# A change to a kernel

A Trainium2 kernel in raw Bass. Each change is traced through the code before it is run; then its result is given, and at the end why.

## The inputs

From the reference program:

~~~python
kernel_name = 'mk_adaln_d1_jaxref_r4_c55e5d'
_drawn_inputs = setup_inputs
def setup_inputs(seed: int=0):
    np.random.seed(seed)
    _w = jnp.asarray
    def _L0_attn_setup():
        import jax, jax.numpy as jnp
        import numpy as np
        B, T = (4, 512)
        D_MODEL = 256
        N_HEADS = 8
        HEAD_DIM = 64
        KV_LRANK = 64
        def _orthogonalize_per_head(w):
            chunks = w.reshape(N_HEADS, HEAD_DIM, D_MODEL)
            def ns(m):
                A = m @ m.T
                Bm = 1.5 * jnp.eye(HEAD_DIM, dtype=m.dtype) - 0.5 * A
                return Bm @ m
            return jax.vmap(ns)(chunks).reshape(w.shape)
        key = jax.random.key(seed)
        ks = jax.random.split(key, 6)
        def lin(k, out_dim, in_dim):
            bound = 1.0 / np.sqrt(in_dim)
            return jax.random.uniform(k, (out_dim, in_dim), jnp.float32, -bound, bound)
        Wq = _orthogonalize_per_head(lin(ks[0], N_HEADS * HEAD_DIM, D_MODEL))
        return {'x': jax.random.normal(ks[1], (B, T, D_MODEL), jnp.float32), 'Wq': Wq, 'Wkv_down': lin(ks[2], KV_LRANK, D_MODEL), 'Wk_up': lin(ks[3], N_HEADS * HEAD_DIM, KV_LRANK), 'Wv_up': lin(ks[4], N_HEADS * HEAD_DIM, KV_LRANK), 'Wo': lin(ks[5], D_MODEL, N_HEADS * HEAD_DIM)}
    _L0_attn_in = _L0_attn_setup()
    def _L0_ffn_setup():
        import jax, jax.numpy as jnp
        import numpy as np
        R = 64
        key = jax.random.key(seed)
        k1, k2, k3 = jax.random.split(key, 3)
        B, S, D_IN, D_OUT = (8, 1024, 256, 256)
        x = jax.random.normal(k1, (B, S, D_IN), dtype=jnp.float32)
        weight = jax.random.normal(k2, (D_OUT, D_IN), dtype=jnp.float32) * (1.0 / np.sqrt(D_IN))
        disha = jax.random.normal(k3, (R, D_OUT), dtype=jnp.float32) * 0.01
        return {'x': x, 'weight': weight, 'disha': disha}
    _L0_ffn_in = _L0_ffn_setup()
    _L0_c = _w((lambda *s: np.random.randn(*s).astype(np.float32) * 0.05)(16, 256))
    _L0_wmod = _w((lambda *s: np.random.randn(*s).astype(np.float32) * 0.05)(256, 6 * 256) * 256 ** (-0.5))
    _d = {'L0_attn_x': _L0_attn_in['x'], 'L0_attn_Wq': _L0_attn_in['Wq'], 'L0_attn_Wkv_down': _L0_attn_in['Wkv_down'], 'L0_attn_Wk_up': _L0_attn_in['Wk_up'], 'L0_attn_Wv_up': _L0_attn_in['Wv_up'], 'L0_attn_Wo': _L0_attn_in['Wo'], 'L0_ffn_weight': _L0_ffn_in['weight'], 'L0_ffn_disha': _L0_ffn_in['disha'], 'L0_c': _L0_c, 'L0_wmod': _L0_wmod}
    _x0 = _d['L0_attn_x']
    _d['L0_attn_x'] = jax.random.normal(jax.random.fold_in(jax.random.key(seed), 1), (16, 1024, 256), dtype=_x0.dtype)
    del _x0
    return _d
def setup_inputs(seed=0):
    import zlib
    import numpy as np
    out = dict(_drawn_inputs(seed))
    spreads = {}
    factors = {'L0_attn_Wq': 8.0,
     'L0_attn_Wkv_down': 8.0,
     'L0_attn_Wk_up': 8.0,
     'L0_attn_Wv_up': 8.0,
     'L0_attn_Wo': 8.0,
     'L0_ffn_weight': 5.997,
     'L0_ffn_disha': 37.496}
    for name, (base, spread) in spreads.items():
        noise = np.random.default_rng([zlib.crc32(name.encode()), seed]).standard_normal(out[name].shape)
        drawn = base * np.exp(spread * noise) if base else spread * noise
        out[name] = jnp.asarray(drawn.astype(out[name].dtype))
    for name, factor in factors.items():
        out[name] = (out[name] * factor).astype(out[name].dtype)
    return out
~~~

## The kernel

This version passes the check below. Parts that the changes do not touch are left out, as marked.

~~~python
from contextlib import ExitStack
import concourse.bass as bass
from concourse import mybir
P = 128
ALU = mybir.AluOpType
ACT = mybir.ActivationFunctionType
AX_X = mybir.AxisListType.X
F32 = mybir.dt.float32
F32R = mybir.dt.float32r
B, T, D = 16, 1024, 256
H, HD, R = 8, 64, 64
PAIRS = H // 2
HALF = T // 2
NT = T // P
NF = D // P
STEPS = H * NT
SCALE = float(HD) ** -0.5
EPS = 1e-5
GATE_FLOOR = 0.25
CHUNKS = 4
CT = NT // CHUNKS
RING = 4
ADDS = NT - 1
CUTS = 4
MAX_LAG = 28
STATS_STEPS = (2, 2, 3, 4, 8, 8, 9, 9)
APPLY_STEPS = (6, 10)
def step_of(kind, i):
    return {
        "norm_t": (11, 13, 14, 15)[i % 4],
        "latent": 14 + 2 * i,
        "values_t": 21 + i,
        "query": NT * (i + 2) + 2,
        "max_row": STEPS - 4 + NT * i,
        "denominator": NT * (i + 1) + 2,
        "out_proj": 25 + NT * i,
        "norm2_t": 30 + NT * i,
        "ffn": 32 + NT * i,
    }[kind]
LAST = {
# ... lines 41 to 44 left out
BANK_A = {"norm_t": (2 * NF, 1), "values_t": (2, 1), "max_row": (H, 1), "denominator": (H, 0), "norm2_t": (CHUNKS, -1)}
BANK_B = {"latent": (2, 1), "query": (2 * PAIRS, 1), "out_proj": (CHUNKS, -1), "ffn": (CHUNKS, -1)}
class Count:
    def __init__(self, i, per, base):
        self.i, self.per, self.base = i, per, base
    def __add__(self, k):
        if isinstance(k, Count):
            return Count(self.i, self.per + k.per, self.base + k.base)
        return Count(self.i, self.per, self.base + k)
    def __sub__(self, k):
        return self + -k
    def __mul__(self, k):
        return Count(self.i, self.per * k, self.base * k)
    __radd__, __rmul__ = __add__, __mul__
    def value(self):
        return self.i * self.per + self.base
def value(n):
    return n.value() if isinstance(n, Count) else n
class Slot:
    def __init__(self, c, par, has_n=True, has_c=True, has_o=True):
        self.c, self.n, self.o = c, c + 1, c - 1
        self.par = par
        self.has_n, self.has_c, self.has_o = has_n, has_c, has_o
        self.lists = [self._pieces(x) for x in (BANK_A, BANK_B)]
    def _batch(self, which):
        return {1: (self.n, self.has_n), 0: (self.c, self.has_c), -1: (self.o, self.has_o)}[which]
    def step(self, kind, i):
        if kind in LAST and not self.has_c:
            return LAST[kind][i]
        return step_of(kind, i)
    def _pieces(self, bank):
        found = []
        for rank, (kind, (count, which)) in enumerate(bank.items()):
            for i in range(count):
                s = self.step(kind, i)
                w = which
                if s >= STEPS:
                    s, w = s - STEPS, which - 1
                batch, there = self._batch(w)
                if there:
                    found.append((s, rank, kind, i, w))
        return sorted(found)
    def at(self, s):
        return [(kind, i, bank, self._batch(w)[0], w) for bank, pieces in enumerate(self.lists)
                for (t, _, kind, i, w) in pieces if t == s]
    def before(self, bank):
        if isinstance(self.c, int):
            return sum(len(flagged(c).lists[bank]) for c in range(-1, self.c))
        return (self.c - 1) * len(self.lists[bank]) + flagged(1).before(bank)
    def through(self, bank, kind, i):
        names = [(k, j) for (_, _, k, j, _) in self.lists[bank]]
        return self.before(bank) + names.index((kind, i))
    def max_bank(self, m, ps_max, ps_scores):
        return ps_scores if not self.has_c and self.has_n and m % 2 else ps_max
    def max_item(self, s):
        if s >= MAX_LAG:
            return (self.n, s - MAX_LAG) if self.has_n else None
        return (self.c, STEPS - MAX_LAG + s) if self.has_c else None
def flagged(c):
    return Slot(c, c % 2, has_n=c + 1 < B, has_c=0 <= c < B, has_o=c > 0)
def first(z):
    return isinstance(z.n, int) and z.n == 0
def run_slots(eng, body):
    body(flagged(-1))
    body(flagged(0))
    with eng.Fori(0, (B - 2) // 2) as i:
        for u in range(2):
            body(Slot(Count(i, 2, 1 + u), (1 + u) % 2))
    body(flagged(B - 1))
    body(flagged(B))
def need(eng, sem, count):
    if isinstance(count, Count):
        assert count.base > 0, "a wait inside the loop is against zero at first"
    if isinstance(count, Count) or count > 0:
        eng.wait_ge(sem, value(count))
def need_alone(eng, sem, count):
    need(eng, sem, count)
    eng.nop(nofuse=True)
def adaln_block(nc, x, wq, wkv_down, wk_up, wv_up, wo, weight, disha, c, wmod, out):
    gates_dram = nc.dram_tensor("gates_scratch", [B, 2 * D], F32, kind="Internal").ap()
    with ExitStack() as ctx:
        def sb(name, shape, dt=F32):
            return ctx.enter_context(nc.sbuf_tensor(name, shape, dt))
        def psum(name, shape):
            return ctx.enter_context(nc.psum_tensor(name, shape, F32))
        def sem(name):
            return ctx.enter_context(nc.semaphore(name))
# ... lines 132 to 135 left out
        ps_a, ps_b = ps_side
        ps_score = [ps_scores[:, i * HALF:(i + 1) * HALF] for i in range(2)]
        ident = sb("ident", [P, P])
        ones_cols = sb("ones_cols", [P, R])
        ones_row = sb("ones_row", [NT, P], F32R)
        minus_half = sb("minus_half", [P, NT])
        w_query = sb("w_query", [P, NF, H * R])
        w_latent = sb("w_latent", [P, NF, P])
        w_out = sb("w_out", [P, PAIRS, D])
        w_ffn = sb("w_ffn", [P, NF, D])
        mod_cols = sb("mod_cols", [P, B, 8])
# ... lines 147 to 149 left out
        mod1 = sb("mod1", [P, 4])
        mod2 = sb("mod2", [P, 4])
        x_in = sb("x_in", [P, NT, D])
        stats1 = sb("stats1", [P, NT, 6])
        moments1 = sb("moments1", [P, NT, 2])
        rstd1 = sb("rstd1", [P, 3, NT])
        h_t = sb("h_t", [P, NF, T])
        latent_t = x_in[:, 0:NT // 2, :].rearrange("p t d -> p (t d)")
        key_hi = [sb(f"key_hi{i}", [P, T], F32R) for i in range(2)]
        key_lo = [sb(f"key_lo{i}", [P, T], F32R) for i in range(2)]
        values = [sb(f"values{i}", [P, NT, R]) for i in range(2)]
        query = sb("query", [P, H, T], F32R)
        query_m = sb("query_m", [P, 2, T], F32R)
        neg_max = sb("neg_max", [P, STEPS])
        max_row = [sb(f"max_row{i}", [NT, P], F32R) for i in range(2)]
        probs = sb("probs", [P, RING, T])
        prob_sum = [sb(f"prob_sum{i}", [P, T]) for i in range(2)]
        prob_total = sb("prob_total", [P, HALF])
        recip = sb("recip", [P, HALF])
        mixed_raw = sb("mixed_raw", [P, HALF])
        mixed = [sb(f"mixed{i}", [P, PAIRS, T]) for i in range(2)]
        x_res = [sb(f"x_res{i}", [P, CT, D]) for i in range(CHUNKS)]
# ... lines 172 to 186 left out
        s_c = stage[1][:, 2560:2560 + NF * B].rearrange("p (k b) -> p k b", k=NF)
        s_silu = stage[1][:, 2592:2592 + 3 * NF * B].rearrange("p (j k b) -> p j k b", j=3, k=NF)
        s_wo_t = stage[1][:, 2688:3712].rearrange("p (k n) -> p k n", k=PAIRS)
        s_gate = [m[0:B, :, :] for m in x_mid]
        wmod_loaded = sem("wmod_loaded")
        qk_loaded = sem("qk_loaded")
        out_weights_loaded = sem("out_weights_loaded")
# ... lines 194 to 199 left out
        fold_a_kept = sem("fold_a_kept")
# ... lines 201 to 215 left out
        a_full, b_full = full
        a_drained = sem("a_drained")
        b_drained = sem("b_drained")
        query_hi_done = sem("query_hi_done")
        key_hi_done = sem("key_hi_done")
        adds_done = sem("adds_done")
        heads_done = sem("heads_done")
        heads_kept = sem("heads_kept")
        recips_done = sem("recips_done")
        head_mixed = sem("head_mixed")
        stats1_steps = sem("stats1_steps")
        rstd1_steps = sem("rstd1_steps")
        x_normed = sem("x_normed")
# ... lines 229 to 237 left out
        def _(sp):
            for k in range(NF):
                sp.dma_start(s_c[:, k, :], c[:, k * P:(k + 1) * P].rearrange("b p -> p b"),
                             allow_slow_non_contiguous=True).then_inc(c_loaded, 16)
            sp.dma_start(s_wq, wq.rearrange("(k p) n -> p k n", p=P)).then_inc(qk_loaded, 16)
            sp.dma_start(s_wk, wk_up.rearrange("(k p) n -> p k n", p=P)).then_inc(qk_loaded, 16)
# ... lines 244 to 253 left out
            def slot(z):
                for s in range(STEPS):
                    if s == 0 and z.has_n:
                        if not first(z):
                            need_alone(sp, a_full, z.before(0))
                            sp.dma_start(x_in[:, :, :], x_v[value(z.n)]).then_inc(x_loaded, 16)
                        else:
                            sp.wait_ge(gate_steps, 3 + CHUNKS)
                            for g in range(CHUNKS):
                                j, cols = g // 2, slice(g % 2 * P, (g % 2 + 1) * P)
                                sp.dma_start(gates_dram[:, g * P:(g + 1) * P], s_gate[g][:, j, cols]).then_inc(out_stored[g], 16)
                            for g in range(CHUNKS):
                                sp.wait_ge(out_stored[g], 16)
                    if s == 1 and z.has_o:
                        need_alone(sp, b_drained, z.before(1))
                        sp.dma_start(gates[:, :, :].rearrange("p k d -> p (k d)"),
                                     gates_dram[bass.ds(value(z.o), 1), :].partition_broadcast(P)).then_inc(gates_loaded, 16)
                        for g in range(CHUNKS):
                            sp.dma_start(x_res[g][:, :, :], x_v[value(z.o)][:, g * CT:(g + 1) * CT, :]).then_inc(x_res_loaded[g], 16)
                    if z.has_n and s == step_of("latent", 1) + 2:
                        need_alone(sp, b_drained, z.through(1, "latent", 1) + 1)
                        sp.dma_start(key_lo[1 - z.par][P - 1:P, :].bitcast(F32), ones_row[:, :].bitcast(F32)).then_inc(key_row_set, 16)
                    for j in range(H):
                        copy, row = STEPS + NT * (j - 1) + 1, step_of("max_row", j) + 1
                        late = row >= STEPS
                        b, there = (z.c, z.has_c) if late else (z.n, z.has_n)
                        if s == copy % STEPS and there:
                            need_alone(sp, scores_ready, 2 * NT * (H * b + j - 1))
                            if j == 0:
                                need_alone(sp, b_drained, z.through(1, "query", 1) + 1)
                            elif j == 6:
                                need_alone(sp, b_drained, z.through(1, "query", 7) + 1)
                            elif j in (2, 4):
                                need_alone(sp, b_drained, z.before(1))
                            sp.dma_start(query_m[:, j % 2, :].bitcast(F32), query[:, j, :].bitcast(F32)).then_inc(query_m_copied, 16)
                        if s == row % STEPS and there:
                            need_alone(sp, a_drained, z.through(0, "max_row", j) + 1)
                            need_alone(sp, query_m_copied, 16 * (H * b + j + 1))
                            need_alone(sp, max_row_set, 16 * (H * b + j))
                            sp.dma_start(query_m[P - 1:P, j % 2, :].bitcast(F32),
                                         max_row[j % 2][:, :].bitcast(F32)).then_inc(max_row_set, 16)
                    for g in range(CHUNKS):
                        if z.has_o and s == z.step("ffn", g) + 1:
                            need_alone(sp, b_drained, z.through(1, "ffn", g) + 1)
                            sp.dma_start(out_v[value(z.o)][:, g * CT:(g + 1) * CT, :], x_mid[g][:, :, :]).then_inc(out_stored[g], 16)
# ... lines 299 to 302 left out
        def _(pe):
# ... lines 304 to 339 left out
            for j, part in enumerate((1, 0, 4, 3)):
                for f in range(NF):
                    for k in range(NF):
                        last = nc.tensor.matmul(ps_a[:, (2 * j + f) * B:(2 * j + f + 1) * B],
                                                s_wmod[:, k, part * D + f * P:part * D + (f + 1) * P],
                                                s_silu[:, 2, k, :], start=(k == 0), stop=(k == NF - 1))
            last.then_inc(fold_b, 1)
            pe.wait_ge(fold_b_kept, 10)
            pe.wait_ge(gate_steps, 2)
            def mix(z, s, steps_done):
                h, k = divmod(s, NT)
                par = z.par
                if k == 0:
                    need(pe, heads_kept, H * z.c + h - 1)
                for half in range(2):
                    last = nc.tensor.matmul(ps_mix[h % 2][half * R:half * R + R, :], values[par][:, k, :],
                                     probs[:, s % RING, half * HALF:(half + 1) * HALF],
                                     start=(k == 0), stop=(k == NT - 1))
                if k == NT - 1:
                    last.then_inc(heads_done, 1)
            def slot(z):
                for s in range(STEPS):
                    h, k = divmod(s, NT)
                    if z.has_c:
                        if k == 0:
                            need(pe, max_row_set, 16 * (H * z.c + h + 1))
                        if s == 0:
                            need(pe, key_row_set, 16 * (z.c + 1))
                            if isinstance(z.c, int) and z.c == 0:
                                pe.wait_ge(maxima_done, STEPS - MAX_LAG)
                        for half in range(2):
                            cols = slice(half * HALF, (half + 1) * HALF)
# ... lines 372 to 374 left out
                            nc.tensor.matmul(ps_score[half], key_lo[z.par][:, k * P:(k + 1) * P],
                                             query_m[:, h % 2, cols], start=False, stop=True).then_inc(scores_ready, 1)
                    if s == 0 and z.has_o:
                        if not z.has_c:
# ... lines 379 to 386 left out
                    if item:
                        b, m = item
                        hm, qt = divmod(m, NT)
                        kpar = (1 - z.par) if s >= MAX_LAG else z.par
                        if m % (2 * NT) == 0:
                            need(pe, b_drained, z.through(1, "query", 2 * (hm // 2) + 1) + 1)
                        need(pe, maxima_done, STEPS * b + m - (0 if z.has_c else 1))
                        bank = z.max_bank(m, ps_max, ps_scores)
                        for half in range(2):
                            last = nc.tensor.matmul(bank[:, half * HALF:(half + 1) * HALF],
                                                    query[:, hm, qt * P:(qt + 1) * P],
                                                    key_hi[kpar][:, half * HALF:(half + 1) * HALF],
                                                    start=True, stop=True)
                        last.then_inc(max_scores_ready, 1)
                    for kind, i, bank, b, w in z.at(s):
                        count = z.through(bank, kind, i)
# ... lines 403 to 410 left out
                                last = nc.tensor.transpose(side[:, t * P:(t + 1) * P],
                                                           x_in[:, t0 + t, f * P:(f + 1) * P], ident[:, :])
                        elif kind == "latent":
                            need(pe, a_drained, z.through(0, "norm_t", NF * i + NF - 1) + 1)
                            need(pe, b_drained, count)
                            for f in range(NF):
                                last = nc.tensor.matmul(side[:, :], w_latent[:, f, :], h_t[:, f, i * HALF:(i + 1) * HALF],
                                                        start=(f == 0), stop=(f == NF - 1))
                        elif kind == "values_t":
                            if i == 0:
                                need(pe, key_hi_done, 4 * (b + 1))
# ... lines 422 to 425 left out
                        elif kind == "query":
                            need(pe, b_drained, count)
                            p, half = divmod(i, 2)
                            for f in range(NF):
                                last = nc.tensor.matmul(side[:, :], w_query[:, f, p * P:(p + 1) * P],
                                                        h_t[:, f, half * HALF:(half + 1) * HALF],
                                                        start=(f == 0), stop=(f == NF - 1))
                        elif kind == "max_row":
                            need(pe, maxima_done, STEPS * b + NT * (i + 1))
                            need(pe, a_drained, count)
                            last = nc.tensor.matmul(side[0:NT, 0:P], neg_max[:, NT * i:NT * (i + 1)], ident[:, :],
                                                    start=True, stop=True)
                        elif kind == "denominator":
                            need(pe, adds_done, ADDS * (H * b + i + 1))
                            need(pe, a_drained, count)
                            for half in range(2):
                                last = nc.tensor.matmul(side[half * R:half * R + R, :], ones_cols[:, :],
                                                        prob_sum[i % 2][:, half * HALF:(half + 1) * HALF],
                                                        start=True, stop=True)
                        elif kind == "out_proj":
                            if i == 0:
                                need(pe, head_mixed, 2 * H * (b + 1))
# ... lines 448 to 462 left out
                        elif kind == "ffn":
                            need(pe, a_drained, z.through(0, "norm2_t", i) + 1)
                            need(pe, b_drained, count)
                            for j in range(CT):
                                for f in range(NF):
                                    last = nc.tensor.matmul(side[:, j * D:(j + 1) * D], h2_t[:, f, j * P:(j + 1) * P],
                                                            w_ffn_gated[:, f, :], start=(f == 0), stop=(f == NF - 1))
                        last.then_inc(full[bank], 1)
            def values_drained(z):
                before = flagged(z.c - 1) if isinstance(z.c, int) else Slot(z.c - 1, 1 - z.par)
                if not isinstance(z.c, int):
                    names = [(kind, i) for (_, _, kind, i, _) in before.lists[0]]
                    return z.before(0) - (len(names) - names.index(("values_t", 1)) - 1)
                return before.through(0, "values_t", 1) + 1
            run_slots(pe, slot)
        @block.scalar
        def _(act):
            act.wait_ge(c_loaded, 32)
            nc.scalar.activation(s_silu[:, 0, :, :], s_c, ACT.Exp, scale=-1.0).then_inc(exp_c_made, 1)
            def slot(z):
                for s in range(STEPS):
                    h, k = divmod(s, NT)
                    if z.has_c:
                        old = s - RING
                        ho, ko = divmod(old, NT)
                        need(act, adds_done, ADDS * (H * z.c + ho) + max(ko, 1))
                        for half in range(2):
                            need(act, scores_ready, 2 * (STEPS * z.c + s) + half + 1)
                            nc.scalar.activation(probs[:, s % RING, half * HALF:(half + 1) * HALF], ps_score[half],
                                                 ACT.Exp, scale=SCALE).then_inc(exps_done, 1)
                    if k == 0 and (z.has_c if h else z.has_o):
                        head, bank_of = (H * z.c + h - 1, (h - 1) % 2) if h else (H * z.o + H - 1, 1)
                        need(act, heads_done, head + 1)
                        need(act, head_mixed, 2 * head)
                        nc.scalar.activation(mixed_raw[:, :], ps_mix[bank_of][:, :], ACT.Copy).then_inc(heads_kept, 1)
                    for kind, i, bank, b, w in z.at(s):
                        count = z.through(bank, kind, i)
                        if kind == "query":
                            need(act, b_full, count + 1)
                            p, half = divmod(i, 2)
                            for j in range(2):
                                nc.scalar.activation(query[0:R, 2 * p + j, half * HALF:(half + 1) * HALF],
                                                     ps_b[j * R:(j + 1) * R, :], ACT.Copy).then_inc(query_hi_done, 1)
                        elif kind == "latent":
                            need(act, b_full, count + 1)
                            cols = slice(i * HALF, (i + 1) * HALF)
                            nc.scalar.activation(key_hi[1 - z.par][:, cols], ps_b[:, :], ACT.Copy).then_inc(key_hi_done, 1)
                            nc.scalar.activation(latent_t[:, cols], ps_b[:, :], ACT.Copy).then_inc(key_hi_done, 1)
                        elif kind == "norm_t":
                            if i == 0:
                                need(act, mod1_set, b + 1)
                            need(act, a_full, count + 1)
                            half, f = divmod(i, NF)
                            nc.scalar.activation(h_t[:, f, half * HALF:(half + 1) * HALF], ps_a[:, :], ACT.Identity,
                                                 scale=mod1[:, f:f + 1], bias=mod1[:, NF + f:NF + f + 1]).then_inc(a_drained, 1)
                        elif kind == "values_t":
                            need(act, a_full, count + 1)
                            nc.scalar.activation(values[1 - z.par][:, 4 * i:4 * i + 4, :],
                                                 ps_a[:, :].rearrange("p (t n) -> p t n", t=4)[:, :, 0:R],
                                                 ACT.Copy).then_inc(a_drained, 1)
                        elif kind == "denominator":
                            need(act, a_full, count + 1)
                            need(act, recips_done, CUTS * (H * b + i))
                            nc.scalar.activation(prob_total[:, :], ps_a[:, :], ACT.Copy).then_inc(a_drained, 1)
                        elif kind == "norm2_t":
                            if i == 0:
                                need(act, mod2_set, b + 1)
                            need(act, a_full, count + 1)
                            for f in range(NF):
                                last = nc.scalar.activation(h2_t[:, f, :], ps_a[:, f * CT * P:(f + 1) * CT * P], ACT.Identity,
                                                            scale=mod2[:, f:f + 1], bias=mod2[:, NF + f:NF + f + 1])
                            last.then_inc(a_drained, 1)
                        elif kind == "max_row":
                            need(act, a_full, count + 1)
                            need(act, max_row_set, 16 * (H * b + i - 1))
                            nc.scalar.activation(max_row[i % 2][:, :], ps_a[0:NT, 0:P], ACT.Copy).then_inc(a_drained, 1)
            run_slots(act, slot)
        @block.gpsimd
        def _(pool):
            nc.gpsimd.memset(ident[:, :], 0.0).then_inc(consts_made, 1)
            pool.wait_ge(consts_made, 1)
            nc.gpsimd.affine_select(out=ident[:, :], in_=ident[:, :], compare_op=ALU.not_equal, fill=1.0, base=0,
                                    pattern=[[-1, P]], channel_multiplier=1).then_inc(ident_made, 1)
            nc.gpsimd.memset(ones_cols[:, :], 1.0).then_inc(consts_made, 1)
            nc.gpsimd.memset(minus_half[:, :], -0.5).then_inc(consts_made, 1)
            nc.gpsimd.memset(ones_row[:, :].bitcast(F32), 1.0).then_inc(consts_made, 1)
            def inverse_root(moments, rstd, steps, count):
                nc.gpsimd.tensor_scalar(rstd[:, 0, :], moments[:, :, 1], EPS, None, ALU.add).then_inc(steps, 1)
                nc.gpsimd.tensor_scalar(rstd[:, 2, :], moments[:, :, 0], -1.0, None, ALU.mult).then_inc(steps, 1)
                need(pool, steps, count + 2)
                n = rstd.shape[2]
                nc.gpsimd.tensor_tensor(out=rstd[:, 1, :], in0=rstd[:, 0, :], in1=minus_half[:, 0:n], op=ALU.pow).then_inc(steps, 1)
                need_alone(pool, steps, count + 3)
            def add_probs(z, s):
                h, k = divmod(s, NT)
                if k == 0:
                    return
                done = ADDS * (H * z.c + h) + k - 1
                total = prob_sum[h % 2]
                need(pool, exps_done, 2 * (STEPS * z.c + s + 1))
                if k > 1:
                    need(pool, adds_done, done)
                before = probs[:, (s - 1) % RING, :] if k == 1 else total[:, :]
                nc.gpsimd.tensor_tensor(out=total[:, :], in0=before, in1=probs[:, s % RING, :], op=ALU.add).then_inc(adds_done, 1)
            def slot(z):
                for s in range(STEPS):
                    if s == 0 and z.has_o:
                        add_probs(Slot(z.o, 1 - z.par), STEPS - 1)
                    if s > 0 and z.has_c:
                        add_probs(z, s - 1)
                    if s == 0:
                        if z.has_o:
                            need(pool, a_drained, z.before(0))
                            nc.gpsimd.tensor_copy(mod2[:, :], mod_cols[:, bass.ds(value(z.o), 1), 4:8].rearrange("p b k -> p (b k)")).then_inc(mod2_set, 1)
                    if s in APPLY_STEPS and z.has_n:
                        half = APPLY_STEPS.index(s)
                        tiles = slice(half * NT // 2, (half + 1) * NT // 2)
                        need_alone(pool, stats1_steps, 2 * NT * z.n + NT * (half + 1))
                        inverse_root(moments1[:, tiles, :], rstd1[:, :, tiles], rstd1_steps, 3 * (2 * z.n + half))
                        for t in range(NT)[tiles]:
                            nc.gpsimd.tensor_scalar(x_in[:, t, :], x_in[:, t, :], rstd1[:, 2, t:t + 1], rstd1[:, 1, t:t + 1],
                                                    ALU.add, ALU.mult).then_inc(x_normed, 1)
                    if s == APPLY_STEPS[-1] and z.has_n:
                        need(pool, a_drained, z.before(0))
                        if first(z):
                            pool.wait_ge(fold_b_kept, 10)
                        nc.gpsimd.tensor_copy(mod1[:, :], mod_cols[:, bass.ds(value(z.n), 1), 0:4].rearrange("p b k -> p (b k)")).then_inc(mod1_set, 1)
                    if s == (15 if z.has_c else 1) and z.has_o:
                        need(pool, gates_loaded, 16 * (z.o + 1))
                        need(pool, b_full, z.before(1))
                        nc.gpsimd.tensor_tensor(out=w_out_gated[:, :, :], in0=w_out[:, :, :],
                                                in1=gates[:, 0:1, :].broadcast_to([P, PAIRS, D]), op=ALU.mult).then_inc(gated, 1)
                        nc.gpsimd.tensor_tensor(out=w_ffn_gated[:, :, :], in0=w_ffn[:, :, :],
                                                in1=gates[:, 1:2, :].broadcast_to([P, NF, D]), op=ALU.mult).then_inc(gated, 1)
                    for g in range(CHUNKS):
                        if z.has_o and s == z.step("out_proj", g) + 2:
                            need_alone(pool, stats2_steps, 2 * (NT * z.o + CT * (g + 1)))
                            inverse_root(moments2[g % 2], rstd2[g % 2], rstd2_steps, 3 * (CHUNKS * z.o + g))
                            for j in range(CT):
                                nc.gpsimd.tensor_scalar(x_norm2[g % 2][:, j, :], x_mid[g][:, j, :], rstd2[g % 2][:, 2, j:j + 1],
                                                        rstd2[g % 2][:, 1, j:j + 1], ALU.add, ALU.mult).then_inc(x_normed2, 1)
            run_slots(pool, slot)
        @block.vector
        def _(dve):
            def statistics(n, t):
                if t == 0:
                    need(dve, x_loaded, 16 * (n + 1))
                nc.vector.bn_stats(stats1[:, t, :], x_in[:, t, :]).then_inc(stats1_steps, 1)
                need_alone(dve, stats1_steps, 2 * (NT * n + t) + 1)
                nc.vector.bn_aggr(moments1[:, t, :], stats1[:, t, :]).then_inc(stats1_steps, 1)
# ... lines 613 to 640 left out
            dve.wait_ge(gate_steps, 2)
            nc.vector.tensor_scalar(size, size, GATE_FLOOR, None, ALU.max).then_inc(gate_steps, 1)
            dve.wait_ge(gate_steps, 3)
            for g in range(CHUNKS):
                j, cols = g // 2, slice(g % 2 * P, (g % 2 + 1) * P)
                nc.vector.tensor_tensor(s_gate[g][:, j, cols], size[:, j, cols], sign[:, j, cols], ALU.mult).then_inc(gate_steps, 1)
            dve.wait_ge(fold_b, 1)
            for j in range(2):
                for k in range(2):
                    nc.vector.tensor_copy(w_out[j * R:(j + 1) * R, 2 * k:2 * k + 2, :],
                                          fold_out[2 * j + k][j * R:(j + 1) * R, :].rearrange("p (q n) -> p q n", q=2)).then_inc(fold_b_kept, 1)
            for k in range(NF):
                nc.vector.tensor_tensor(w_ffn[:, k, :], ps_max[:, k * HALF:k * HALF + D], s_disha, ALU.add).then_inc(fold_b_kept, 1)
            cols = ps_a[:, 0:8 * B].rearrange("p (j b) -> p b j", b=B)
            for j in range(2):
                nc.vector.tensor_scalar(mod_cols[:, :, 4 * j:4 * j + 4], cols[:, :, 4 * j:4 * j + 4], 0.0, None, ALU.add).then_inc(fold_b_kept, 1)
            dve.wait_ge(fold_b_kept, 8)
            for j in range(2):
                nc.vector.tensor_scalar(mod_cols[:, :, 4 * j:4 * j + 2], mod_cols[:, :, 4 * j:4 * j + 2], 1.0, None, ALU.add).then_inc(fold_b_kept, 1)
            def divide(z, s):
                for lag in range(1, CUTS + 2):
                    for kind, i, bank, b, w in z.at(s - lag):
                        if kind != "denominator":
                            continue
                        if lag <= CUTS:
                            if lag == 1:
                                need(dve, a_drained, z.through(bank, kind, i) + 1)
                            cols = slice((lag - 1) * HALF // CUTS, lag * HALF // CUTS)
                            nc.vector.reciprocal(recip[:, cols], prob_total[:, cols]).then_inc(recips_done, 1)
                            continue
                        need(dve, recips_done, CUTS * (H * b + i + 1))
                        need(dve, heads_kept, H * b + i + 1)
                        mpar = z.par if w == 0 else 1 - z.par
                        rows = slice((i % 2) * R, (i % 2) * R + R)
                        for half in range(2):
                            part = slice(half * R, half * R + R)
                            nc.vector.tensor_tensor(mixed[mpar][rows, i // 2, half * HALF:(half + 1) * HALF],
                                                    mixed_raw[part, :], recip[part, :], ALU.mult).then_inc(head_mixed, 1)
            def slot(z):
                for s in range(STEPS):
                    item = z.max_item(s)
                    if item:
                        b, m = item
                        need(dve, max_scores_ready, STEPS * b + m + 1)
                        nc.vector.tensor_reduce(neg_max[:, m:m + 1], z.max_bank(m, ps_max, ps_scores)[:, :], AX_X, ALU.max, negate=True).then_inc(maxima_done, 1)
                    divide(z, s)
                    for t in range(NT):
                        if z.has_n and not first(z) and s == STATS_STEPS[t]:
                            statistics(z.n, t)
                    for kind, i, bank, b, w in z.at(s):
                        if bank == 0:
                            continue
                        count = z.through(bank, kind, i)
                        if kind == "query":
                            need(dve, query_hi_done, 4 * PAIRS * b + 2 * (i + 1))
                            p, half = divmod(i, 2)
                            cols = slice(half * HALF, (half + 1) * HALF)
                            for j in range(2):
                                last = nc.vector.tensor_tensor(query[R:P, 2 * p + j, cols], ps_b[j * R:(j + 1) * R, :],
                                                               query[0:R, 2 * p + j, cols].bitcast(F32), ALU.subtract)
                            last.then_inc(b_drained, 1)
                        elif kind == "latent":
                            need(dve, key_hi_done, 4 * b + 2 * (i + 1))
                            cols = slice(i * HALF, (i + 1) * HALF)
                            nc.vector.tensor_tensor(key_lo[1 - z.par][:, cols], ps_b[:, :],
                                                    key_hi[1 - z.par][:, cols].bitcast(F32), ALU.subtract).then_inc(b_drained, 1)
                        elif kind == "out_proj":
                            need(dve, b_full, count + 1)
                            need(dve, x_res_loaded[i], 16 * (b + 1))
                            need(dve, out_stored[i], 16 * (b + 1))
                            nc.vector.tensor_tensor(x_mid[i][:, :, :], ps_b[:, :].rearrange("p (j d) -> p j d", j=CT),
                                                    x_res[i][:, :, :], ALU.add).then_inc(b_drained, 1)
                            need(dve, b_drained, count + 1)
                            for j in range(CT):
                                nc.vector.bn_stats(stats2[i % 2][:, j, :], x_mid[i][:, j, :]).then_inc(stats2_steps, 1)
                            need_alone(dve, stats2_steps, 2 * (NT * b + CT * i) + CT)
                            for j in range(CT):
                                nc.vector.bn_aggr(moments2[i % 2][:, j, :], stats2[i % 2][:, j, :]).then_inc(stats2_steps, 1)
                        elif kind == "ffn":
                            need(dve, b_full, count + 1)
                            nc.vector.tensor_tensor(x_mid[i][:, :, :], ps_b[:, :].rearrange("p (j d) -> p j d", j=CT),
                                                    x_mid[i][:, :, :], ALU.add).then_inc(b_drained, 1)
            run_slots(dve, slot)
_INS = ['L0_attn_x', 'L0_attn_Wq', 'L0_attn_Wkv_down', 'L0_attn_Wk_up', 'L0_attn_Wv_up', 'L0_attn_Wo',
        'L0_ffn_weight', 'L0_ffn_disha', 'L0_c', 'L0_wmod']
_OUTS = [((B, T, D), 'float32')]
def kernel(**inputs):
# ... lines 728 to 733 left out
    for name in _INS:
        a = _np.ascontiguousarray(inputs[name])
        arrays[f"in_{name}_dram"] = a
        args.append(nc.dram_tensor(f"in_{name}_dram", a.shape, _mybir.dt.from_np(a.dtype), kind="ExternalInput").ap())
    for i, (shape, dtype) in enumerate(_OUTS):
        dt = _mybir.dt.from_np(_np.dtype(dtype))
        args.append(nc.dram_tensor(f"out_{i}_dram", shape, dt, kind="ExternalOutput").ap())
# ... lines 741 to 745 left out
~~~

## The check

Each version is built for the chip and then run in the instruction-level simulator with its race detector on. The run must end, and the outputs must be finite and agree with the reference within bounds. A version can fail by a data race, a semaphore race, a deadlock, NaN or inf, wrong values, a read of memory that it has not written, or a refusal by the build. The simulator fills memory that was never written with NaN and refuses most reads of bytes that still belong to an earlier tile. The race detector takes semaphore waits and drains, with what follows from them, as order. Queue order serves between TensorE's matmuls and transposes, except in the row-tile case below; on another engine it does not order a compute instruction's write after an earlier compute instruction's read, whatever the distance. It also counts as data races, when nothing orders them, two engines on one PSUM bank and 32-partition quadrant, reads included; two matmuls from different row tiles of one tiling mode into one bank and quadrant; and two Pool instructions in which different Q7 cores both read or both write the same 16 partitions, the cores being counted from each operand's start partition. A wait on an engine's compute instruction covers its earlier compute instructions. Most reads of SBUF or PSUM bytes last written under another tensor's name are refused, padding included.

## Change 1, to the kernel above

~~~diff
--- before.py
+++ after.py
@@ -21,14 +21,17 @@
 CT = NT // CHUNKS
 RING = 4
 ADDS = NT - 1
-CUTS = 4
+CUTS = 2
+QUARTERS = 4
+QW, QP = T // QUARTERS, P // QUARTERS
+MIX_LAGS = (4, 5)
 MAX_LAG = 28
 STATS_STEPS = (2, 2, 3, 4, 8, 8, 9, 9)
 APPLY_STEPS = (6, 10)
 def step_of(kind, i):
     return {
         "norm_t": (11, 13, 14, 15)[i % 4],
-        "latent": 14 + 2 * i,
+        "latent": 15 + 2 * i,
         "values_t": 21 + i,
         "query": NT * (i + 2) + 2,
         "max_row": STEPS - 4 + NT * i,
@@ -136,11 +139,11 @@
         ps_a, ps_b = ps_side
         ps_score = [ps_scores[:, i * HALF:(i + 1) * HALF] for i in range(2)]
         ident = sb("ident", [P, P])
-        ones_cols = sb("ones_cols", [P, R])
+        ones_cols = sb("ones_cols", [P, QP])
         ones_row = sb("ones_row", [NT, P], F32R)
         minus_half = sb("minus_half", [P, NT])
-        w_query = sb("w_query", [P, NF, H * R])
-        w_latent = sb("w_latent", [P, NF, P])
+        w_in_hi = sb("w_in_hi", [P, NF, H * R + P], F32R)
+        w_in_lo = sb("w_in_lo", [P, NF, H * R + P], F32R)
         w_out = sb("w_out", [P, PAIRS, D])
         w_ffn = sb("w_ffn", [P, NF, D])
         mod_cols = sb("mod_cols", [P, B, 8])
@@ -153,7 +156,9 @@
         stats1 = sb("stats1", [P, NT, 6])
         moments1 = sb("moments1", [P, NT, 2])
         rstd1 = sb("rstd1", [P, 3, NT])
-        h_t = sb("h_t", [P, NF, T])
+        h_hi = sb("h_hi", [P, NF, T], F32R)
+        h_lo = sb("h_lo", [P, NF, T], F32R)
+        h_whole = sb("h_whole", [P, 2, HALF])
         latent_t = x_in[:, 0:NT // 2, :].rearrange("p t d -> p (t d)")
         key_hi = [sb(f"key_hi{i}", [P, T], F32R) for i in range(2)]
         key_lo = [sb(f"key_lo{i}", [P, T], F32R) for i in range(2)]
@@ -164,8 +169,8 @@
         max_row = [sb(f"max_row{i}", [NT, P], F32R) for i in range(2)]
         probs = sb("probs", [P, RING, T])
         prob_sum = [sb(f"prob_sum{i}", [P, T]) for i in range(2)]
-        prob_total = sb("prob_total", [P, HALF])
-        recip = sb("recip", [P, HALF])
+        prob_total = sb("prob_total", [P, QW])
+        recip = sb("recip", [P, QW])
         mixed_raw = sb("mixed_raw", [P, HALF])
         mixed = [sb(f"mixed{i}", [P, PAIRS, T]) for i in range(2)]
         x_res = [sb(f"x_res{i}", [P, CT, D]) for i in range(CHUNKS)]
@@ -187,6 +192,8 @@
         s_c = stage[1][:, 2560:2560 + NF * B].rearrange("p (k b) -> p k b", k=NF)
         s_silu = stage[1][:, 2592:2592 + 3 * NF * B].rearrange("p (j k b) -> p j k b", j=3, k=NF)
         s_wo_t = stage[1][:, 2688:3712].rearrange("p (k n) -> p k n", k=PAIRS)
+        s_w_in = probs[:, 0:2, 0:H * R + P]
+        w_query, w_latent = s_w_in[:, :, 0:H * R], s_w_in[:, :, H * R:]
         s_gate = [m[0:B, :, :] for m in x_mid]
         wmod_loaded = sem("wmod_loaded")
         qk_loaded = sem("qk_loaded")
@@ -216,6 +223,10 @@
         a_full, b_full = full
         a_drained = sem("a_drained")
         b_drained = sem("b_drained")
+        h_hi_done = sem("h_hi_done")
+        h_split = sem("h_split")
+        w_hi_done = sem("w_hi_done")
+        w_split = sem("w_split")
         query_hi_done = sem("query_hi_done")
         key_hi_done = sem("key_hi_done")
         adds_done = sem("adds_done")
@@ -346,6 +357,12 @@
             last.then_inc(fold_b, 1)
             pe.wait_ge(fold_b_kept, 10)
             pe.wait_ge(gate_steps, 2)
+            def project(side, rows, cols):
+                products = [(w, h, f) for f in range(NF) for w, h in ((w_in_hi, h_hi), (w_in_hi, h_lo), (w_in_lo, h_hi))]
+                for j, (w, h, f) in enumerate(products):
+                    last = nc.tensor.matmul(side[:, :], w[:, f, rows], h[:, f, cols],
+                                            start=(j == 0), stop=(j == len(products) - 1))
+                return last
             def mix(z, s, steps_done):
                 h, k = divmod(s, NT)
                 par = z.par
@@ -389,7 +406,9 @@
                         hm, qt = divmod(m, NT)
                         kpar = (1 - z.par) if s >= MAX_LAG else z.par
                         if m % (2 * NT) == 0:
-                            need(pe, b_drained, z.through(1, "query", 2 * (hm // 2) + 1) + 1)
+                            made = ("query", 2 * (hm // 2) + 1)
+                            here = made in [p[2:4] for p in z.lists[1] if (p[4] == 0) == (s < MAX_LAG)]
+                            need(pe, b_drained, z.through(1, *made) + 1 if here else z.before(1))
                         need(pe, maxima_done, STEPS * b + m - (0 if z.has_c else 1))
                         bank = z.max_bank(m, ps_max, ps_scores)
                         for half in range(2):
@@ -411,11 +430,11 @@
                                 last = nc.tensor.transpose(side[:, t * P:(t + 1) * P],
                                                            x_in[:, t0 + t, f * P:(f + 1) * P], ident[:, :])
                         elif kind == "latent":
-                            need(pe, a_drained, z.through(0, "norm_t", NF * i + NF - 1) + 1)
+                            need(pe, h_split, 2 * NF * b + NF * (i + 1))
+                            if first(z):
+                                pe.wait_ge(w_split, 1)
                             need(pe, b_drained, count)
-                            for f in range(NF):
-                                last = nc.tensor.matmul(side[:, :], w_latent[:, f, :], h_t[:, f, i * HALF:(i + 1) * HALF],
-                                                        start=(f == 0), stop=(f == NF - 1))
+                            last = project(side, slice(H * R, H * R + P), slice(i * HALF, (i + 1) * HALF))
                         elif kind == "values_t":
                             if i == 0:
                                 need(pe, key_hi_done, 4 * (b + 1))
@@ -426,10 +445,7 @@
                         elif kind == "query":
                             need(pe, b_drained, count)
                             p, half = divmod(i, 2)
-                            for f in range(NF):
-                                last = nc.tensor.matmul(side[:, :], w_query[:, f, p * P:(p + 1) * P],
-                                                        h_t[:, f, half * HALF:(half + 1) * HALF],
-                                                        start=(f == 0), stop=(f == NF - 1))
+                            last = project(side, slice(p * P, (p + 1) * P), slice(half * HALF, (half + 1) * HALF))
                         elif kind == "max_row":
                             need(pe, maxima_done, STEPS * b + NT * (i + 1))
                             need(pe, a_drained, count)
@@ -438,10 +454,9 @@
                         elif kind == "denominator":
                             need(pe, adds_done, ADDS * (H * b + i + 1))
                             need(pe, a_drained, count)
-                            for half in range(2):
-                                last = nc.tensor.matmul(side[half * R:half * R + R, :], ones_cols[:, :],
-                                                        prob_sum[i % 2][:, half * HALF:(half + 1) * HALF],
-                                                        start=True, stop=True)
+                            for q in range(QUARTERS):
+                                last = nc.tensor.matmul(side[q * QP:(q + 1) * QP, 0:QW], ones_cols[:, :],
+                                                        prob_sum[i % 2][:, q * QW:(q + 1) * QW], start=True, stop=True)
                         elif kind == "out_proj":
                             if i == 0:
                                 need(pe, head_mixed, 2 * H * (b + 1))
@@ -479,6 +494,8 @@
         def _(act):
             act.wait_ge(c_loaded, 32)
             nc.scalar.activation(s_silu[:, 0, :, :], s_c, ACT.Exp, scale=-1.0).then_inc(exp_c_made, 1)
+            act.wait_ge(fold_a_kept, 8)
+            nc.scalar.activation(w_in_hi[:, :, :], s_w_in, ACT.Copy).then_inc(w_hi_done, 1)
             def slot(z):
                 for s in range(STEPS):
                     h, k = divmod(s, NT)
@@ -513,8 +530,11 @@
                                 need(act, mod1_set, b + 1)
                             need(act, a_full, count + 1)
                             half, f = divmod(i, NF)
-                            nc.scalar.activation(h_t[:, f, half * HALF:(half + 1) * HALF], ps_a[:, :], ACT.Identity,
-                                                 scale=mod1[:, f:f + 1], bias=mod1[:, NF + f:NF + f + 1]).then_inc(a_drained, 1)
+                            need(act, h_split, 2 * NF * b + i - 1)
+                            cols = slice(half * HALF, (half + 1) * HALF)
+                            for part, done in ((h_hi[:, f, cols], h_hi_done), (h_whole[:, i % 2, :], a_drained)):
+                                nc.scalar.activation(part, ps_a[:, :], ACT.Identity,
+                                                     scale=mod1[:, f:f + 1], bias=mod1[:, NF + f:NF + f + 1]).then_inc(done, 1)
                         elif kind == "values_t":
                             need(act, a_full, count + 1)
                             nc.scalar.activation(values[1 - z.par][:, 4 * i:4 * i + 4, :],
@@ -523,7 +543,7 @@
                         elif kind == "denominator":
                             need(act, a_full, count + 1)
                             need(act, recips_done, CUTS * (H * b + i))
-                            nc.scalar.activation(prob_total[:, :], ps_a[:, :], ACT.Copy).then_inc(a_drained, 1)
+                            nc.scalar.activation(prob_total[:, :], ps_a[:, 0:QW], ACT.Copy).then_inc(a_drained, 1)
                         elif kind == "norm2_t":
                             if i == 0:
                                 need(act, mod2_set, b + 1)
@@ -658,24 +678,30 @@
             for j in range(2):
                 nc.vector.tensor_scalar(mod_cols[:, :, 4 * j:4 * j + 2], mod_cols[:, :, 4 * j:4 * j + 2], 1.0, None, ALU.add).then_inc(fold_b_kept, 1)
             def divide(z, s):
-                for lag in range(1, CUTS + 2):
+                for lag in (*range(1, CUTS + 1), *MIX_LAGS):
                     for kind, i, bank, b, w in z.at(s - lag):
                         if kind != "denominator":
                             continue
                         if lag <= CUTS:
                             if lag == 1:
                                 need(dve, a_drained, z.through(bank, kind, i) + 1)
-                            cols = slice((lag - 1) * HALF // CUTS, lag * HALF // CUTS)
+                            cols = slice((lag - 1) * QW // CUTS, lag * QW // CUTS)
                             nc.vector.reciprocal(recip[:, cols], prob_total[:, cols]).then_inc(recips_done, 1)
                             continue
                         need(dve, recips_done, CUTS * (H * b + i + 1))
                         need(dve, heads_kept, H * b + i + 1)
                         mpar = z.par if w == 0 else 1 - z.par
-                        rows = slice((i % 2) * R, (i % 2) * R + R)
-                        for half in range(2):
-                            part = slice(half * R, half * R + R)
-                            nc.vector.tensor_tensor(mixed[mpar][rows, i // 2, half * HALF:(half + 1) * HALF],
-                                                    mixed_raw[part, :], recip[part, :], ALU.mult).then_inc(head_mixed, 1)
+                        half = MIX_LAGS.index(lag)
+                        for q in (2 * half, 2 * half + 1):
+                            for part in range(0, R, QP):
+                                row = i % 2 * R + part
+                                last = nc.vector.tensor_tensor(
+                                    mixed[mpar][row:row + QP, i // 2, q * QW:(q + 1) * QW],
+                                    mixed_raw[half * R + part:half * R + part + QP, q % 2 * QW:(q % 2 + 1) * QW],
+                                    recip[q * QP:(q + 1) * QP, :], ALU.mult)
+                        last.then_inc(head_mixed, 1)
+            dve.wait_ge(w_hi_done, 1)
+            nc.vector.tensor_tensor(w_in_lo[:, :, :], s_w_in, w_in_hi[:, :, :].bitcast(F32), ALU.subtract).then_inc(w_split, 1)
             def slot(z):
                 for s in range(STEPS):
                     item = z.max_item(s)
@@ -684,6 +710,14 @@
                         need(dve, max_scores_ready, STEPS * b + m + 1)
                         nc.vector.tensor_reduce(neg_max[:, m:m + 1], z.max_bank(m, ps_max, ps_scores)[:, :], AX_X, ALU.max, negate=True).then_inc(maxima_done, 1)
                     divide(z, s)
+                    for kind, i, bank, b, w in z.at(s - 1):
+                        if kind == "norm_t":
+                            need(dve, h_hi_done, 2 * NF * b + i + 1)
+                            need(dve, a_drained, z.through(bank, kind, i) + 1)
+                            half, f = divmod(i, NF)
+                            cols = slice(half * HALF, (half + 1) * HALF)
+                            nc.vector.tensor_tensor(h_lo[:, f, cols], h_whole[:, i % 2, :], h_hi[:, f, cols].bitcast(F32),
+                                                    ALU.subtract).then_inc(h_split, 1)
                     for t in range(NT):
                         if z.has_n and not first(z) and s == STATS_STEPS[t]:
                             statistics(z.n, t)
~~~

### Trace

1. The hunks, in order:
- Constants: `CUTS` 4→2, `QUARTERS`=4, `QW`=256, `QP`=32, `MIX_LAGS`=(4, 5), and latents move to steps 15 and 17.
- SBUF: `ones_cols` becomes [128,32]. `w_in_hi`/`w_in_lo` are [128,2,640] F32R. `h_hi`/`h_lo` replace `h_t`, and `h_whole` is new. `prob_total`/`recip` shrink to [128,256].
- `w_query`/`w_latent` become views of `probs[:, 0:2, 0:640]`.
- Semaphores `h_hi_done`, `h_split`, `w_hi_done`, `w_split` are added.
- PE: `project`, the wait before row maxima, the latent waits, and four denominator matmuls.
- ACT: the `w_in_hi` copy, two norm writes, and a 256-wide `prob_total` copy.
- DVE: new reciprocal cuts, quarter-wise mixing, the `w_in_lo` subtraction and the `h_lo` subtraction.

2. Space. Removed: 5120 (weights) + 8192 (`h_t`) + 128 + 1024 + 1024 = 15488 B. Added: 10240 + 16384 + 4096 = 30720 B. Net growth is 15232 B per partition. Printed buffers after the change come to about 184 KB. The omitted gates, gated weights, `x_mid`, `x_norm2` and `h2_t` add roughly 20 KB if shaped as their uses show. That gives near 202 KB against about 208 KiB. The exact total cannot be formed because some allocations are left out, but nothing printed exceeds the limit.

3. Weight views. Do later writes of `probs` destroy the weights early? DVE reads `s_w_in` after `w_hi_done` and then increments `w_split`. PE executes `pe.wait_ge(w_split, 1)` at latent 0 of slot -1, step 15. The first `scores_ready` increment comes from a later PE matmul in slot 0, and ACT waits for it before writing `probs[:, 0]`. ACT's own read is covered by the same chain, since DVE waited on `w_hi_done`. The order holds. The fold writes behind `fold_a_kept >= 8`, and the definition of `stage`, are left out, so neither that count nor an overlap of staging with `probs` can be checked.

4. Projection operands. `w[:, f, rows]` is [128,128] and `h[:, f, cols]` is [128,512], both F32R, with output [128,512] in one bank. There are six products per group, with start at j=0 and stop at j=5. hi·hi + hi·lo + lo·hi omits only lo·lo, so it is close to fp32. Latent rows are 512:640 and query rows p·128, which match the views.

5. `h_whole` has two buffers. ACT for norm i waits `h_split >= 4b + i - 1`, so the split of i-2 is done before its buffer is overwritten: for i=2 the count 4b+1 covers i=0. DVE waits `h_hi_done >= 4b+i+1` and the matching `a_drained`. Are `h_hi`/`h_lo` overwritten while old queries are read? Query 7 is at step 74, that is step 10 of the next slot; norm_t 0 is at step 11. ACT waits on that later PE transpose through `a_full`, and a wait on a PE instruction covers the earlier ones. DVE follows ACT. No race.

6. Latent timing. The norms are at 11, 13, 14, 15 and DVE splits them at 12, 14, 15, 16. Latent 0 at 15 needs `h_split` 4b+2, available from step 14. Latent 1 at 17 needs 4b+4, available from step 16. At step 15 PE handles bank A first, so norm_t 3 precedes latent 0; DVE takes split 2 before latent 0. No cycle appears. `latent_t` columns 0:512 overlay x_in tiles 0 and 1, whose transposes (norms 0 and 1) precede latent 0 on PE, and `b_full` covers them.

7. Row maxima wait. For m=0, 16, 32 at s=28, 44, 60 the queries 1, 3, 5 sit at steps 26, 42, 58 with w=1, and `(False) == (False)` selects them. For m=48 at s=12, query 7 sits at step 10 with w=0, and both sides are True. `made` is a tuple and `p[2:4]` is a tuple. The counts name the intended queries.

8. Denominators. Each matmul has K=128, M=32, N=256 and writes partitions 0, 32, 64, 96. The Trainium skill's TensorE page admits those output starts as column tiles. All four use one row tile, so no row-tile conflict arises. `prob_total` then holds in partitions 32q..32q+31 the sums for columns 256q..256q+255, and ACT writes all 128×256 before DVE reads.

9. Reciprocals. `QW // CUTS` = 128, so lags 1 and 2 cover 0:128 and 128:256. Two increments per head match `CUTS * (H*b+i+1)`. Is `recip` overwritten while the mix of the previous head reads it? Denominator i is at 8(i+1)+2 and its mixes are at +4 and +5. The next reciprocal waits ACT's `a_drained`, and ACT earlier waited `head_mixed >= 2*(i+1)`. Two increments are made per head, so both halves are complete. Ordered.

10. Mix indices. For i=0, half=0, q=0: part=0 writes `mixed` rows 0:32 from `mixed_raw[0:32, 0:256]` and `recip[0:32, :]`. For part=32 it writes rows 32:64 from `mixed_raw[32:64, 0:256]` and `recip[0:32, :]`. The values are right, since each recip quarter is replicated over its 32 partitions.

11. Are those operands legal for VectorE? Both inputs of this `tensor_tensor` lie in SBUF. With q=0, part=32, in0 starts at partition 32 and in1 at partition 0. With q=1, part=0, they start at 0 and 32. With q=3, part=0, they start at 64 and 96. Half of the eight instructions per head have unequal starts. The old lines used the same `part` slice for both inputs.

12. The Trainium skill's VectorE page says the compiler back end compares the start partitions of the SBUF inputs of `tensor_tensor` and refuses the instruction (NCC_IBIR297) when they differ. No semaphore alters that. The same page describes a trn2 hang when a later DVE instruction reads a shared quadrant through the second read interface with no wait, explicit DRAIN or held instruction after the first, up to and including the later one.

13. Other new DVE subtractions: `s_w_in` with `w_in_hi`, and `h_whole` with `h_hi`, all start at partition 0. The query subtraction pairs PSUM with SBUF, so only one input is in SBUF. The refusal concerns the mix only.

14. Weighing. Synchronisation, counts and arithmetic close on the printed lines. The unequal-start `tensor_tensor` is present in every head and is met when the version is built, before any run. The forecast is a refusal by the build. The remaining doubt is whether this build applies that comparison, together with the left-out fold lines.

Verdict before the run: the build refuses it (chance of passing: 23 in 100).

### Result

The version passed the check.

## Why change 1 passed

A near version deadlocked:

~~~text
DeadlockException: Deadlock detected!
simulate(): machine quiescent with 12 timeline(s) still parked — deadlock:
  Core 0: DVE waits for PE, PE waits for ACT, ACT waits for DVE.
  The program has branches, so an instruction said to be still to come may never run.
  Core 0: DVE is stuck at I-10718 (TensorReduce, kernel.py:698): max_scores_ready (Sem128) is 102 and must be >= 103. PE I-2236 (Matmult, kernel.py:410) adds 1 on each pass of its loop, and PE is stuck in that loop at I-2267; 155 more instructions would add to it.
[cut]
~~~

From that version to this one (the hunks that bear on the fault; 15 others are left out):

~~~diff
--- before.py
+++ after.py
@@ -25,5 +25,5 @@
 QUARTERS = 4
 QW, QP = T // QUARTERS, P // QUARTERS
-MIX_LAG = 6
+MIX_LAGS = (4, 5)
 MAX_LAG = 28
 STATS_STEPS = (2, 2, 3, 4, 8, 8, 9, 9)
@@ -672,5 +679,5 @@
                 nc.vector.tensor_scalar(mod_cols[:, :, 4 * j:4 * j + 2], mod_cols[:, :, 4 * j:4 * j + 2], 1.0, None, ALU.add).then_inc(fold_b_kept, 1)
             def divide(z, s):
-                for lag in (*range(1, CUTS + 1), MIX_LAG):
+                for lag in (*range(1, CUTS + 1), *MIX_LAGS):
                     for kind, i, bank, b, w in z.at(s - lag):
                         if kind != "denominator":
@@ -680,14 +687,20 @@
                                 need(dve, a_drained, z.through(bank, kind, i) + 1)
                             cols = slice((lag - 1) * QW // CUTS, lag * QW // CUTS)
-                            nc.vector.reciprocal(recip_parts[:, cols], prob_total[:, cols]).then_inc(recips_done, 1)
+                            nc.vector.reciprocal(recip[:, cols], prob_total[:, cols]).then_inc(recips_done, 1)
                             continue
-                        need(dve, recips_spread, 16 * 8 * (H * b + i + 1))
+                        need(dve, recips_done, CUTS * (H * b + i + 1))
                         need(dve, heads_kept, H * b + i + 1)
                         mpar = z.par if w == 0 else 1 - z.par
-                        rows = slice((i % 2) * R, (i % 2) * R + R)
-                        for half in range(2):
-                            part = slice(half * R, half * R + R)
-                            nc.vector.tensor_tensor(mixed[mpar][rows, i // 2, half * HALF:(half + 1) * HALF],
-                                                    mixed_raw[part, :], recip[part, :], ALU.mult).then_inc(head_mixed, 1)
+                        half = MIX_LAGS.index(lag)
+                        for q in (2 * half, 2 * half + 1):
+                            for part in range(0, R, QP):
+                                row = i % 2 * R + part
+                                last = nc.vector.tensor_tensor(
+                                    mixed[mpar][row:row + QP, i // 2, q * QW:(q + 1) * QW],
+                                    mixed_raw[half * R + part:half * R + part + QP, q % 2 * QW:(q % 2 + 1) * QW],
+                                    recip[q * QP:(q + 1) * QP, :], ALU.mult)
+                        last.then_inc(head_mixed, 1)
+            dve.wait_ge(w_hi_done, 1)
+            nc.vector.tensor_tensor(w_in_lo[:, :, :], s_w_in, w_in_hi[:, :, :].bitcast(F32), ALU.subtract).then_inc(w_split, 1)
             def slot(z):
                 for s in range(STEPS):
~~~

The weakest place is the slot boundary in `divide`. It looks back with `z.at(s - lag)`, and a negative step matches no piece. Denominators 0 to 6 stand at `NT * (i + 1) + 2`, so head 6 is at step 58. The last lag may therefore be at most 5: 58 + 5 = 63, the last step. `MIX_LAGS = (4, 5)` just fits. The earlier kernel's `range(1, CUTS + 2)` with `CUTS` 4 also ended at 5.

The near version had `MIX_LAG = 6`, and 58 + 6 = 64 is never visited, so head 6's mix was never issued. In slot 1 at step 0, ACT runs its exps and then waits `need(act, head_mixed, 2 * head)` with head 7, that is 14. Only heads 0 to 5 were mixed, giving 12.

The message fits. DVE needs `max_scores_ready` 103 = 64 + 38 + 1, which is item m=38 of batch 1, at step 2 of slot 1. PE likely waits there for ACT's step-1 exps; that wait is not named. The deciding rule comes from the code. In the passing version each lag also adds one `head_mixed`, two per head.

The mix's unequal starts did not make this check's build refuse, although the Trainium skill's VectorE page gives NCC_IBIR297.

On a chip. No chip run of this version is shown, and a pass in the simulator leaves that open.

The trace in hindsight. Step 14 and the last sentence of step 13 went wrong: they carried the page's compiler rule over to this check as the likely outcome, although step 14 kept a doubt. Step 11 is true: the four unequal-start multiplies per head are real. The result contradicts the forecast refusal. Step 2's figure of about 184 KB for the printed buffers is also high: their shapes add up to about 179.5 KB, which does not change its conclusion.

Step 12 also named the hang without testing it. Within each half the A instructions are the second and third of four, and the next one always starts its output in the other quadrant (`row = i % 2 * R + part`), so it is held. The page's model gives no hang there.

Step 9 stated "mixes are at +4 and +5" and proved `recip` safe, yet never ran the last denominator before the boundary. It assumed every lag is reached. `z.at(s - lag)`, with step 58 and `STEPS` 64, shows that 5 is the limit and that the change meets it exactly.

To carry over. When a change sets a lag that is looked up inside one slot, add the largest lag to the latest piece and check that it stays below the slot's step count. For a VectorE operation whose SBUF inputs start in different quadrants, run the page's held and hang conditions on its neighbours, and treat the compiler's refusal as a separate question.
